# A change to a kernel

A Trainium2 kernel in Tile for eight cores. Each change is traced through the code before it is run; then its result is given, and at the end why.

## The inputs

From the reference program:

~~~python
kernel_name = 'mk_adj_preln_d2_adj_512_ac8174'
_drawn_inputs = setup_float32
def setup_float32(seed: int = 0):
    np.random.seed(seed)
    _w = jnp.asarray
    def _rec_inputs():
        import jax
        import jax.numpy as jnp
        _gk = jax.random.key(0)
        x = -0.0002928 + 1 * jax.random.normal(jax.random.fold_in(_gk, 1), (3327, 512), jnp.float32)
        _a = jax.random.bernoulli(jax.random.fold_in(_gk, 2), 0.00961827, (3327, 3327))
        _a = jnp.logical_or(_a, jnp.eye(3327, dtype=bool))
        _af = _a.astype(jnp.float32)
        adj = _af
        return x, adj
    x, adj = _rec_inputs()
    def _L0_gnn_setup():
        import jax, jax.numpy as jnp
        import numpy as np
        N = 8192
        F_IN = 512
        F_OUT = 512
        DENSITY = 0.01
        key = jax.random.key(0)
        k_x, k_adj, k_w, k_b = jax.random.split(key, 4)
        input_features = jax.random.normal(k_x, (N, F_IN), dtype=jnp.float32)
        adj = (jax.random.uniform(k_adj, (N, N)) < DENSITY).astype(jnp.float32)
        idx = jnp.arange(N)
        adj = adj.at[idx, idx].set(1.0)
        W = jax.random.normal(k_w, (F_IN, F_OUT), dtype=jnp.float32) / np.sqrt(F_IN)
        b = jax.random.normal(k_b, (F_OUT,), dtype=jnp.float32) * 0.01
        return {'input_features': input_features, 'adj': adj, 'W': W, 'b': b}
    _L0_gnn_all = _L0_gnn_setup()
    _L0_gnn_in = {k: v for k, v in _L0_gnn_all.items() if k in ('W', 'b', )}
    del _L0_gnn_all
    def _L1_gnn_setup():
        import jax, jax.numpy as jnp
        import numpy as np
        N_HEADS = 4
        N_HIDDEN = 512
        SLOPE = 0.01
        NEG = -1000000000.0
        key = jax.random.key(0)
        k1, k2, k3, k4 = jax.random.split(key, 4)
        N, F_IN = (8192, 512)
        h = jax.random.normal(k1, (N, F_IN), dtype=jnp.float32)
        W = jax.random.normal(k2, (F_IN, N_HIDDEN * N_HEADS), dtype=jnp.float32) * 0.05
        a = jax.random.normal(k3, (N_HEADS, 2 * N_HIDDEN, 1), dtype=jnp.float32) * 0.05
        adj_mat = jnp.where(jax.random.uniform(k4, (N, N)) < 0.01, 0.0, NEG).astype(jnp.float32)
        return {'h': h, 'adj_mat': adj_mat, 'W': W, 'a': a}
    _L1_gnn_all = _L1_gnn_setup()
    _L1_gnn_in = {k: v for k, v in _L1_gnn_all.items() if k in ('W', 'a', )}
    del _L1_gnn_all
    return {
        "x": x,
        "adj": adj,
        "L0_gnn_W": _L0_gnn_in["W"],
        "L0_gnn_b": _L0_gnn_in["b"],
        "L1_gnn_W": _L1_gnn_in["W"],
        "L1_gnn_a": _L1_gnn_in["a"],
    }
def setup_float32(seed=0):
    import zlib
    import numpy as np
    out = dict(_drawn_inputs(seed))
    spreads = {}
    factors = {'L0_gnn_b': 6.089, 'L1_gnn_a': 5.031}
    for name, (base, spread) in spreads.items():
        noise = np.random.default_rng([zlib.crc32(name.encode()), seed]).standard_normal(out[name].shape)
        drawn = base * np.exp(spread * noise) if base else spread * noise
        out[name] = jnp.asarray(drawn.astype(out[name].dtype))
    for name, factor in factors.items():
        out[name] = (out[name] * factor).astype(out[name].dtype)
    return out
def setup_inputs():
    return {k: jnp.asarray(v).astype(jnp.bfloat16) for k, v in setup_float32(0).items()}
~~~

## The kernel

This version passes the check below.

~~~python
import concourse.bass as bass
import concourse.tile as tile
from concourse import mybir
from concourse.libnrt import (
    PhysicalAddress,
    get_dma_mask_from_physical,
    logical_to_physical_core_id,
)
N = 3327
F = 512
NP = 3328
NT = 26
LI = 416
H = 4
DUP = 3296
STAG = [26, 18, 10, 26]
FP = mybir.dt.float32
BF = mybir.dt.bfloat16
ALU = mybir.AluOpType
ACT = mybir.ActivationFunctionType
AX = mybir.AxisListType
ET = mybir.EngineType
GROUP = [list(range(8))]
PS = [128, 128, 128, 32]
RCLAMP = 1.1420073898156842e26
EPS = 1e-5
def input_shard_spec():
    return {}
def isl(t):
    return slice(128 * t, 128 * t + PS[t])
def kernel(tc, ins, outs):
    nc = tc.nc
    x, adj = ins["x"], ins["adj"]
    W0, b0 = ins["L0_gnn_W"], ins["L0_gnn_b"]
    W1, a1 = ins["L1_gnn_W"], ins["L1_gnn_a"]
    out = outs[0]
    pid = nc.partition_id()
    lrow = nc.s_assert_within(
        3072 + 32 * pid - (pid + 1) // 8, 3072, 3295,
        skip_runtime_bounds_check_because="pid is in range(8)",
    )
    with (
        tc.sbuf_pool(name="sb", bufs=1) as sb,
        tc.sbuf_pool(name="wk", bufs=2) as wk,
        tc.psum_pool(name="pa", bufs=4) as pa,
        tc.psum_pool(name="pb", bufs=4) as pb,
        tc.manual_schedule(engines={ET.PE, ET.DVE, ET.Activation, ET.Pool, ET.SP}),
    ):
        ident = sb.tile([128, 128], BF, name="ident")
        misc = sb.tile([128, 12, F], BF, name="misc")
        xo, w0, wsl = misc[:, 0:4, :], misc[:, 4:8, :], misc[:, 8:12, :]
        s1 = misc[:].rearrange("p t f -> p (t f)")[:, 0 : 13 * LI].rearrange(
            "p (j i) -> p j i", i=LI
        )
        adjn = sb.tile([128, 4, NP], BF, name="adjn")
        ptb = adjn[:].rearrange("p t n -> p (t n)")[:, 0 : NT * LI].rearrange(
            "p (j i) -> p j i", i=LI
        )
        adjp = sb.tile([128, 4, 256], BF, name="adjp")
        xall = sb.tile([128, NT, F], BF, name="xall")
        b2 = sb.tile([2, F], BF, name="b2")
        w1 = sb.tile([128, 4, 2048], BF, name="w1")
        asl = sb.tile([128, F], BF, name="asl")
        at = sb.tile([128, NT, LI], BF, name="at")
        ea = sb.tile([128, NT, LI], BF, name="ea")
        degp = sb.tile([128, NT], FP, name="degp")
        degm = sb.tile([128, 8, 3], FP, name="degm")
        degl = sb.tile([32, 8], FP, name="degl")
        rdeg = sb.tile([128, 4], FP, name="rdeg")
        h1all = sb.tile([128, NT, F], BF, name="h1all")
        waown = sb.tile([128, 4], FP, name="waown")
        waall = sb.tile([128, 8, 4], FP, name="waall")
        wab = sb.tile([128, 4, 8], BF, name="wab")
        wad = sb.tile([128, 4, 8], BF, name="wad")
        wsb = sb.tile([128, 4, H, 128], BF, name="wsb")
        x1 = sb.tile([128, 4, F], FP, name="x1")
        h1 = sb.tile([128, 4, F], BF, name="h1")
        aggT = sb.tile([128, 4, LI], BF, name="aggT")
        hT = sb.tile([128, 4, LI], BF, name="hT")
        downt = sb.tile([128, 4, H], FP, name="downt")
        dall = sb.tile([128, NT, H], FP, name="dall")
        vv = sb.tile([128, NT, H], FP, name="vv")
        vp = sb.tile([128, NT, H], FP, name="vp")
        rr = sb.tile([128, H, LI], BF, name="rr")
        mask = sb.tile([128, 1], FP, name="mask")
        nhalf = sb.tile([128, 4], FP, name="nhalf")
        ones4 = sb.tile([128, 1], BF, name="ones4")
        ones1 = sb.tile([128, 1], BF, name="ones1")
        outo = sb.tile([128, 4, F], BF, name="outo")
        outl = sb.tile([32, 8, F], BF, name="outl")
        mvx = sb.tile([128, NT, 2], FP, name="mvx")
        rsx = sb.tile([128, NT], FP, name="rsx")
        nmx = sb.tile([128, NT], FP, name="nmx")
        hl = sb.tile([128, 4, 2], BF, name="hl")
        hlT = sb.tile([2, LI], BF, name="hlT")
        rsf = sb.tile([128, 4], FP, name="rsf")
        oA = xall[:, 0:16, :].rearrange("p (r t) f -> p r t f", t=2)
        oB = xall[:, 16:24, :]
        def load_adj(c0, c1):
            c1a = min(c1, DUP)
            nc.sync.dma_start(
                out=adjn[:, 0:3, c0:c1a],
                in_=adj[bass.ds(384 * pid, 384), c0:c1a].rearrange("(t p) c -> p t c", p=128),
            )
            nc.sync.dma_start(out=adjn[0:32, 3, c0:c1a], in_=adj[bass.ds(lrow, 32), c0:c1a])
        def load_x(t0, t1):
            nc.sync.dma_start(
                out=xall[:, t0:t1, :],
                in_=x[128 * t0 : 128 * t1, :].rearrange("(t p) f -> p t f", p=128),
            )
        nc.scalar.dma_start(
            out=xall[:, 0:2, :], in_=x[0:256, :].rearrange("(t p) f -> p t f", p=128)
        )
        load_adj(0, 512)
        load_x(2, 4)
        load_adj(512, 1280)
        load_x(4, 8)
        load_adj(1280, 2304)
        load_x(8, 12)
        load_adj(2304, NP)
        nc.sync.dma_start(
            out=adjn[:, 0:3, DUP:NP],
            in_=adj[bass.ds(384 * pid, 384), DUP - 1 : N].rearrange("(t p) c -> p t c", p=128),
        )
        nc.sync.dma_start(
            out=adjn[0:32, 3, DUP:NP], in_=adj[bass.ds(lrow, 32), DUP - 1 : N]
        )
        load_x(12, 18)
        load_x(18, 24)
        nc.sync.dma_start(
            out=wsl,
            in_=W1[:, bass.ds((pid // 2) * 512, 512)].rearrange("(k p) f -> p k f", p=128),
        )
        af = a1[:, :, :].rearrange("h c o -> (h c o)")
        nc.sync.dma_start(
            out=asl[:], in_=af[bass.ds(pid * 512, 512)].unsqueeze(0).to_broadcast([128, F])
        )
        nc.sync.dma_start(out=w0, in_=W0[:, :].rearrange("(k p) f -> p k f", p=128))
        nc.sync.dma_start(
            out=xo[:, 0:3, :],
            in_=x[bass.ds(384 * pid, 384), :].rearrange("(t p) f -> p t f", p=128),
        )
        nc.sync.dma_start(out=xo[0:32, 3, :], in_=x[bass.ds(lrow, 32), :])
        nc.sync.dma_start(out=w1[:], in_=W1[:, :].rearrange("(k p) f -> p k f", p=128))
        def load_x_left():
            for u in range(2):
                nc.gpsimd.dma_start(
                    out=xall[0:112, 24 + u, :],
                    in_=x[3072:3296, :].rearrange("(r u q) f -> u r q f", u=2, q=16)[u],
                )
                nc.gpsimd.dma_start(
                    out=xall[112:128, 24 + u, :], in_=x[3295 + 16 * u : 3311 + 16 * u, :]
                )
            nc.gpsimd.dma_start(out=b2[:], in_=b0[:].unsqueeze(0).to_broadcast([2, F]))
        nc.vector.memset(adjn[32:64, 3, :], 0.0)
        nc.vector.memset(adjn[64:128, 3, :], 0.0)
        nc.vector.memset(ident[:], 1.0)
        nc.vector.memset(mask[:], 1.0)
        nc.vector.memset(nhalf[:], -0.5)
        nc.vector.memset(ones4[:], 4.0)
        nc.vector.memset(ones1[:], 1.0)
        nc.vector.memset(rsf[:], 0.0)
        nc.gpsimd.affine_select(
            out=ident[:], in_=ident[:], compare_op=ALU.is_equal, fill=0.0, base=0,
            pattern=[[-1, 128]], channel_multiplier=1,
        )
        nc.gpsimd.affine_select(
            out=mask[:], in_=mask[:], compare_op=ALU.not_equal, fill=0.0, base=-112,
            pattern=[[0, 1]], channel_multiplier=1,
        )
        def adj_T(jp):
            ps = pb.tile([128, 2, LI], BF, name="pt", tag="pb")
            for jj in range(2):
                jt = 2 * jp + jj
                for t in range(4):
                    p = PS[t]
                    if jt < 24:
                        src = adjn[:, t, 128 * jt : 128 * jt + 128]
                    else:
                        src = adjp[:, t, 128 * (jt - 24) : 128 * (jt - 23)]
                    nc.tensor.matmul(
                        ps[:, jj, isl(t)], lhsT=src, rhs=ident[:, :p],
                        is_transpose=True, start=True, stop=True,
                    )
            return ps
        def adj_evac(jp, ps):
            for jj in range(2):
                jt = 2 * jp + jj
                nc.vector.tensor_scalar(
                    out=at[:, jt, :], in0=ps[:, jj, :], scalar1=0.0, scalar2=0.0,
                    op0=ALU.not_equal, op1=ALU.add, accum_out=degp[:, jt : jt + 1],
                )
            nc.scalar.activation(ea[:, 2 * jp : 2 * jp + 2, :], ps[:], ACT.Exp)
        def x_stats(jp):
            a, b = 2 * jp, 2 * jp + 2
            sts = []
            for jt in range(a, b):
                st = wk.tile([128, 6], FP, name="st")
                nc.vector.bn_stats(out=st[:], in_=xall[:, jt, :])
                sts.append(st)
            for jt in range(a, b):
                nc.vector.bn_aggr(out=mvx[:, jt, :], in_=sts[jt - a][:])
            ve = wk.tile([128, 2], FP, name="ve")
            nc.vector.tensor_scalar_add(ve[:], mvx[:, a:b, 1], EPS)
            nc.gpsimd.tensor_tensor(out=rsx[:, a:b], in0=ve[:], in1=nhalf[:, 0:2], op=ALU.pow)
            nc.vector.tensor_scalar_mul(nmx[:, a:b], mvx[:, a:b, 0], -1.0)
            nc.gpsimd.tensor_tensor(
                out=nmx[:, a:b], in0=nmx[:, a:b], in1=rsx[:, a:b], op=ALU.mult
            )
        def x_norm(jp):
            for jt in (2 * jp, 2 * jp + 1):
                nc.scalar.activation(
                    xall[:, jt, :], xall[:, jt, :], ACT.Relu,
                    bias=nmx[:, jt : jt + 1], scale=rsx[:, jt : jt + 1],
                )
        acc = [pa.tile([128, 4, PS[t]], FP, name="acc", tag="pa") for t in range(3)]
        acl = pa.tile([128, 144], FP, name="acl", tag="pa")
        acc.append(acl[:, 0:128].rearrange("p (k i) -> p k i", k=4))
        rsp = acl[:, 128:132]
        def mm(jt, t):
            for k in range(4):
                nc.tensor.matmul(
                    acc[t][:, k, :], lhsT=xall[:, jt, 128 * k : 128 * k + 128],
                    rhs=at[:, jt, isl(t)], start=(jt == 0 and k == 0),
                    stop=(jt == NT - 1 and k == 3), skip_group_check=True,
                )
        def rowsum(jt):
            for t in range(4):
                p = PS[t]
                nc.tensor.matmul(
                    rsp[:p, t : t + 1], lhsT=at[:, jt, isl(t)], rhs=ones1[:],
                    start=False, stop=(jt == NT - 1), skip_group_check=True,
                )
        def step(s):
            if s < 13:
                if s == 12:
                    for t in range(4):
                        nc.vector.tensor_copy(
                            adjp[:, t, :].rearrange("p (u r q) -> p u r q", u=2, q=16),
                            adjn[:, t, 3072:3328].rearrange(
                                "p (r u q) -> p u r q", u=2, q=16
                            ),
                        )
                ps = adj_T(s)
                x_stats(s)
                if s > 0:
                    x_norm(s - 1)
                adj_evac(s, ps)
                if s == 12:
                    nc.vector.tensor_scalar_mul(at[:, 24, :], at[:, 24, :], mask[:])
                    nc.gpsimd.tensor_scalar_mul(ea[:, 24, :], ea[:, 24, :], mask[:])
            elif s == 13:
                x_norm(12)
            if s >= 3:
                for jt in (2 * s - 6, 2 * s - 5):
                    for t in (0, 3, 1, 2):
                        if jt < STAG[t]:
                            mm(jt, t)
                if s in (8, 11, 14):
                    for jt in range((0, 8, 16)[s // 3 - 2], (8, 16, 26)[s // 3 - 2]):
                        rowsum(jt)
        PRE = 5
        for s in range(PRE):
            step(s)
        load_x_left()
        collective_outs = [h1all[:], waall[:], degm[:], degl[:], dall[:]]
        with tc.collective(replica_groups=GROUP, shared_outs=collective_outs, sems=7) as cc:
            s_wa, s_deg, s_h0, s_h1, s_h2, s_h3, s_d = cc.sems
            def bcast(o, i, sem, **kw):
                return cc.remote_dma_broadcast_einops(o, i, remote_sem=sem, **kw)
            for s in range(PRE, 16):
                step(s)
                if s == 9:
                    for k in range(4):
                        nc.vector.scalar_tensor_tensor(
                            out=outo[:, k, :], in0=wsl[:, k, :], scalar=1.0, in1=asl[:],
                            op0=ALU.mult, op1=ALU.mult, accum_out=waown[:, k : k + 1],
                        )
                    inc = bcast(waall[:], waown[:], s_wa, repeat="R p f -> S p R f")
                    cc.wait_inc(s_wa, inc, acquire=[waall[:]])
                if s == 11:
                    nc.vector.tensor_copy(wab[:], waall[:].rearrange("p r k -> p k r"))
                    wdst = waall[:].rearrange("p (h s) k -> p k h s", s=2)
                    nc.vector.tensor_copy(wad[:, :, 0:4], wdst[:, :, :, 1])
                    wlo = wk.tile([128, 4, 4], FP, name="wlo")
                    nc.vector.tensor_tensor(
                        out=wlo[:], in0=wdst[:, :, :, 1], in1=wad[:, :, 0:4], op=ALU.subtract
                    )
                    nc.vector.tensor_copy(wad[:, :, 4:8], wlo[:])
                if s == 12:
                    inc = bcast(
                        degm[:], degp[:, 0:24], s_deg, rearrange="R p (S t) -> S p R t"
                    )
                    for u in range(2):
                        inc += bcast(
                            degl[16 * u : 16 * u + 16, :].unsqueeze(2),
                            degp[:, 24 + u : 25 + u], s_deg,
                            rearrange="R (S p) c -> S p R c",
                        )
                    cc.wait_inc(s_deg, inc, acquire=[degm[:], degl[:]])
                if s == 13:
                    for h in range(H):
                        nc.gpsimd.tensor_copy(
                            wsb[:, :, h, :],
                            wab[:, :, 2 * h : 2 * h + 1].to_broadcast([128, 4, 128]),
                        )
            nc.vector.tensor_copy(rsf[:, 0:3], rsp[:, 0:3])
            nc.vector.tensor_copy(rsf[0:32, 3:4], rsp[0:32, 3:4])
            nc.vector.tensor_copy(hl[:, :, 0], rsf[:])
            nc.vector.tensor_tensor(
                out=hl[:, :, 1], in0=rsf[:], in1=hl[:, :, 0], op=ALU.subtract
            )
            dg = wk.tile([128, 4], FP, name="dg")
            nc.vector.tensor_reduce(
                out=dg[:, 0:3], in_=degm[:].rearrange("p r t -> p t r"), axis=AX.X, op=ALU.add
            )
            nc.vector.tensor_reduce(out=dg[0:32, 3:4], in_=degl[:], axis=AX.X, op=ALU.add)
            nc.vector.reciprocal(rdeg[:, 0:3], dg[:, 0:3])
            nc.vector.reciprocal(rdeg[0:32, 3:4], dg[0:32, 3:4])
            def fin(t):
                for jt in range(STAG[t], NT):
                    mm(jt, t)
                nc.scalar.copy(aggT[:, :, isl(t)], acc[t][:, :, :])
            def bias_rows():
                hp = pb.tile([2, LI], BF, name="hp", tag="pb")
                for t in range(4):
                    p = PS[t]
                    nc.tensor.transpose(hp[:, isl(t)], hl[:p, t, :], ident[:p, :p])
                nc.vector.tensor_copy(hlT[:], hp[:])
            lnb = {}
            def lin0_mm(t):
                p = PS[t]
                ps = pb.tile([128, F], FP, name="pw", tag="pb")
                for k in range(4):
                    nc.tensor.matmul(
                        ps[:p], lhsT=aggT[:, k, isl(t)], rhs=w0[:, k, :],
                        start=(k == 0), stop=False,
                    )
                nc.tensor.matmul(ps[:p], lhsT=hlT[:, isl(t)], rhs=b2[:], start=False, stop=True)
                nc.vector.scalar_tensor_tensor(
                    out=x1[:p, t, :], in0=ps[:p], scalar=rdeg[:p, t : t + 1],
                    in1=xo[:p, t, :], op0=ALU.mult, op1=ALU.add,
                )
            def lin0_ln(t):
                p = PS[t]
                st = wk.tile([128, 6], FP, name="st")
                mv = wk.tile([128, 2], FP, name="mv")
                ve = wk.tile([128, 1], FP, name="ve1")
                rs = wk.tile([128, 1], FP, name=f"rs1{t}")
                nm = wk.tile([128, 1], FP, name=f"nm1{t}")
                nc.vector.bn_stats(out=st[:p], in_=x1[:p, t, :])
                nc.vector.bn_aggr(out=mv[:p], in_=st[:p])
                nc.vector.tensor_scalar_add(ve[:p], mv[:p, 1:2], EPS)
                nc.gpsimd.tensor_tensor(out=rs[:p], in0=ve[:p], in1=nhalf[:p, 0:1], op=ALU.pow)
                nc.vector.tensor_scalar_mul(nm[:p], mv[:p, 0:1], -1.0)
                nc.gpsimd.tensor_tensor(out=nm[:p], in0=nm[:p], in1=rs[:p], op=ALU.mult)
                lnb[t] = (rs, nm)
            def lin0_out(t):
                p = PS[t]
                rs, nm = lnb[t]
                nc.scalar.activation(
                    h1[:p, t, :], x1[:p, t, :], ACT.Relu, bias=nm[:p], scale=rs[:p]
                )
                if t == 3:
                    inc = 0
                    for u in range(2):
                        inc += bcast(
                            h1all[:, 24 + u, :], h1[16 * u : 16 * u + 16, 3, :],
                            s_h3, repeat="R p f -> S (R p) f",
                        )
                    cc.wait_inc(s_h3, inc, acquire=[h1all[:, 24:26, :]])
                else:
                    sem = [s_h0, s_h1, s_h2][t]
                    dst = h1all[:, 0:24, :].rearrange("p (r t) f -> p r t f", r=8)[:, :, t, :]
                    inc = bcast(dst, h1[:, t, :], sem, repeat="R p f -> S p R f")
                    cc.wait_inc(sem, inc, acquire=[dst])
            def proj(t):
                p = PS[t]
                ps = pb.tile([128, 4, 128], BF, name="tp", tag="pb")
                for k in range(4):
                    nc.tensor.transpose(
                        ps[:, k, :p], h1[:p, t, 128 * k : 128 * k + 128], ident[:p, :p]
                    )
                nc.scalar.copy(hT[:, :, isl(t)], ps[:, :, :p])
                dp = pb.tile([128, 8], FP, name="dp", tag="pb")
                for k in range(4):
                    nc.tensor.matmul(
                        dp[:p], lhsT=hT[:, k, isl(t)], rhs=wad[:, k, :],
                        start=(k == 0), stop=(k == 3),
                    )
                dlo = wk.tile([128, 4], FP, name="dlo")
                nc.vector.tensor_copy(dlo[:p], dp[:p, 4:8])
                nc.vector.tensor_tensor(
                    out=downt[:p, t, :], in0=dp[:p, 0:4], in1=dlo[:p], op=ALU.add
                )
            fin(0)
            fin(3)
            bias_rows()
            lin0_mm(0)
            lin0_ln(0)
            fin(1)
            lin0_mm(3)
            lin0_ln(3)
            lin0_out(0)
            fin(2)
            lin0_mm(1)
            lin0_ln(1)
            lin0_out(3)
            lin0_mm(2)
            lin0_ln(2)
            lin0_out(1)
            proj(0)
            proj(3)
            lin0_out(2)
            proj(1)
            proj(2)
            inc = bcast(
                dall[:, 0:24, :].rearrange("p (r t) h -> p r (t h)", r=8),
                downt[:, 0:3, :].rearrange("p t h -> p (t h)"),
                s_d, repeat="R p f -> S p R f",
            )
            for u in range(2):
                inc += bcast(
                    dall[:, 24 + u, :], downt[16 * u : 16 * u + 16, 3, :],
                    s_d, repeat="R p f -> S (R p) f",
                )
            cc.wait_inc(s_d, inc, acquire=[dall[:]])
        dm = wk.tile([128, 4], BF, name="dm")
        nc.vector.tensor_reduce(
            out=dm[:], in_=dall[:].rearrange("p t h -> p h t"), axis=AX.X, op=ALU.max
        )
        sps = []
        for h in range(H):
            sp = pa.tile([128, LI], FP, name="sp", tag="pa")
            for k in range(4):
                nc.tensor.matmul(
                    sp[:], lhsT=wsb[:, k, h, :], rhs=hT[:, k, :], start=(k == 0), stop=(k == 3)
                )
            sps.append(sp)
        dbp = pb.tile([128, H, 128], FP, name="dbp", tag="pb")
        for h in range(H):
            nc.tensor.matmul(
                dbp[:, h, :], lhsT=dm[:, h : h + 1].to_broadcast([128, 128]), rhs=ident[:],
                start=True, stop=True,
            )
        dmx = wk.tile([128, 4], FP, name="dmx")
        nc.vector.tensor_reduce(out=dmx[:], in_=dbp[:], axis=AX.X, op=ALU.max)
        dd = wk.tile([128, NT, H], FP, name="dd")
        nc.vector.tensor_tensor(
            out=dd[:], in0=dall[:], in1=dmx[:].unsqueeze(1).to_broadcast([128, NT, H]),
            op=ALU.subtract,
        )
        dz = wk.tile([128, 4], FP, name="dz")
        nc.vector.tensor_scalar_mul(dz[:], dmx[:], 0.99)
        nc.scalar.activation(vv[:], dd[:], ACT.Exp)
        nc.scalar.activation(vp[:], dd[:], ACT.Exp, scale=0.01)
        for h in range(H):
            nc.scalar.activation(
                rr[:, h, :], sps[h][:], ACT.Exp, bias=dz[:, h : h + 1], scale=0.99
            )
        def clamp(h):
            nc.vector.tensor_scalar_min(rr[:, h, :], rr[:, h, :], RCLAMP)
        clamp(0)
        def pgen(h):
            pt = at if h % 2 == 0 else ptb
            for j0 in range(0, NT, 2):
                for jt in range(j0, j0 + 2):
                    nc.vector.tensor_scalar(
                        out=pt[:, jt, :], in0=rr[:, h, :], scalar1=vv[:, jt, h : h + 1],
                        scalar2=vp[:, jt, h : h + 1], op0=ALU.mult, op1=ALU.max,
                    )
                nc.vector.tensor_tensor(
                    out=pt[:, j0 : j0 + 2, :], in0=pt[:, j0 : j0 + 2, :],
                    in1=ea[:, j0 : j0 + 2, :], op=ALU.mult,
                )
            return pt
        def tree(pt):
            nc.vector.tensor_tensor(out=s1, in0=pt[:, 0:13], in1=pt[:, 13:26], op=ALU.add)
            nc.vector.tensor_tensor(
                out=s1[:, 0:6], in0=s1[:, 0:6], in1=s1[:, 6:12], op=ALU.add
            )
            nc.vector.tensor_tensor(
                out=s1[:, 0:3], in0=s1[:, 0:3], in1=s1[:, 3:6], op=ALU.add
            )
        def den():
            dn = pb.tile([128, 4], FP, name="dn", tag="pb")
            rden = wk.tile([128, 4], FP, name="rden")
            for t in range(4):
                p = PS[t]
                for n, kk in enumerate((0, 1, 2, 12)):
                    nc.tensor.matmul(
                        dn[:p, t : t + 1], lhsT=s1[:, kk, isl(t)], rhs=ones4[:],
                        start=(n == 0), stop=(n == 3),
                    )
            nc.vector.reciprocal(rden[:, 0:3], dn[:, 0:3])
            nc.vector.reciprocal(rden[0:32, 3:4], dn[0:32, 3:4])
            return rden
        def wout_mm(h, t, gt):
            p = PS[t]
            ps = pb.tile([128, F], FP, name="po", tag="pb")
            for k in range(4):
                nc.tensor.matmul(
                    ps[:p], lhsT=gt[:, k, isl(t)], rhs=w1[:, k, 512 * h : 512 * h + 512],
                    start=(k == 0), stop=(k == 3),
                )
            return ps
        def wout_add(h, t, ps, rden):
            p = PS[t]
            dst = outo if h == H - 1 else x1
            nc.vector.scalar_tensor_tensor(
                out=dst[:p, t, :], in0=ps[:p], scalar=rden[:p, t : t + 1],
                in1=x1[:p, t, :], op0=ALU.mult, op1=ALU.add,
            )
        def main_ft(pt, k, gt):
            ps = pa.tile([128, LI], FP, name="pg", tag="pa")
            for jt in range(NT):
                nc.tensor.matmul(
                    ps[:], lhsT=h1all[:, jt, 128 * k : 128 * k + 128],
                    rhs=pt[:, jt, :], start=(jt == 0), stop=(jt == NT - 1),
                )
            nc.scalar.copy(gt[:, k, :], ps[:])
        JO = [3 * r + t for t in range(2) for r in range(8)] + [24, 25] + [
            3 * r + 2 for r in range(8)
        ]
        pt0 = at
        def pgen_pair(h, pt, ja, jb):
            for jt in (ja, jb):
                nc.vector.tensor_scalar(
                    out=pt[:, jt, :], in0=rr[:, h, :], scalar1=vv[:, jt, h : h + 1],
                    scalar2=vp[:, jt, h : h + 1], op0=ALU.mult, op1=ALU.max,
                )
                nc.vector.tensor_tensor(
                    out=pt[:, jt, :], in0=pt[:, jt, :], in1=ea[:, jt, :], op=ALU.mult
                )
        def main_jt(h, pt, extra):
            gt = wk.tile([128, 4, LI], BF, name="gt")
            pgs = [pa.tile([128, LI], FP, name="pg", tag="pa") for _ in range(4)]
            for i in range(0, NT, 2):
                pgen_pair(h, pt, JO[i], JO[i + 1])
                extra(i)
                if i < 20:
                    for jt in (JO[i], JO[i + 1]):
                        for k in range(4):
                            nc.tensor.matmul(
                                pgs[k][:], lhsT=h1all[:, jt, 128 * k : 128 * k + 128],
                                rhs=pt[:, jt, :], start=(jt == JO[0]), stop=False,
                            )
            for k in range(4):
                for jt in JO[20:]:
                    nc.tensor.matmul(
                        pgs[k][:], lhsT=h1all[:, jt, 128 * k : 128 * k + 128],
                        rhs=pt[:, jt, :], start=False, stop=(jt == JO[-1]),
                    )
                nc.scalar.copy(gt[:, k, :], pgs[k][:])
            return gt
        g0 = main_jt(0, at, lambda i: clamp(i // 2 - 1) if i in (4, 6, 8) else None)
        g1 = main_jt(1, ptb, lambda i: None)
        tree(at)
        rden = den()
        pss = [wout_mm(0, t, g0) for t in range(4)]
        p2 = pgen(2)
        for t in range(4):
            wout_add(0, t, pss[t], rden)
        tree(ptb)
        g2 = wk.tile([128, 4, LI], BF, name="gt")
        for k in range(3):
            main_ft(p2, k, g2)
        rden = den()
        pss = [wout_mm(1, t, g1) for t in range(4)]
        pts = [at, ptb, p2, pgen(3)]
        for t in range(4):
            wout_add(1, t, pss[t], rden)
        main_ft(p2, 3, g2)
        prev = g2
        tree(p2)
        pt = pts[3]
        gt = wk.tile([128, 4, LI], BF, name="gt")
        def piece(c0, c1, ks):
            ps = pa.tile([128, len(ks), c1 - c0], FP, name="pp", tag="pa")
            for n, k in enumerate(ks):
                for jt in range(NT):
                    nc.tensor.matmul(
                        ps[:, n, :], lhsT=h1all[:, jt, 128 * k : 128 * k + 128],
                        rhs=pt[:, jt, c0:c1], start=(jt == 0), stop=(jt == NT - 1),
                    )
            nc.scalar.copy(gt[:, ks[0] : ks[-1] + 1, c0:c1], ps[:])
        piece(0, 256, (0, 1))
        rden = den()
        for t in range(4):
            ps = wout_mm(2, t, prev)
            wout_add(2, t, ps, rden)
        tree(pt)
        piece(0, 256, (2, 3))
        rden = den()
        piece(256, 384, (0, 1, 2, 3))
        for t in (0, 1):
            ps = wout_mm(3, t, gt)
            wout_add(3, t, ps, rden)
        piece(384, 416, (0, 1, 2, 3))
        for t in (2, 3):
            ps = wout_mm(3, t, gt)
            wout_add(3, t, ps, rden)
        with tc.collective(
            replica_groups=GROUP, shared_outs=[xall[:, 0:24, :], outl[:]], sems=3
        ) as cc:
            sA, sB, sC = cc.sems
            for arm in tc.SwitchCoreId([ET.Pool, ET.SP]):
                rank = arm.logical % 8
                node = arm.node_id_4
                root_l = arm.logical - rank
                root = logical_to_physical_core_id(root_l, node, trn_type="TRN2")
                if rank == 0:
                    inc = 0
                    for r in range(1, 8):
                        me = logical_to_physical_core_id(root_l + r, node, trn_type="TRN2")
                        inc += bin(get_dma_mask_from_physical(me, root)).count("1")
                    cc.wait_entry_barrier(synchronizes=[xall[:, 0:24, :], outl[:]])
                    o3 = out[0:3072, :].rearrange("(r t p) f -> p r t f", p=128, t=3)
                    cc.wait_inc(sA, inc, acquire=[oA])
                    cc.wait_inc(sB, inc, acquire=[oB])
                    cc.wait_inc(sC, inc, acquire=[outl[:]])
                    nc.sync.dma_start(out=o3[:, 0, 0:2], in_=outo[:, 0:2, :])
                    for t in range(2):
                        nc.sync.dma_start(out=o3[:, 1:8, t], in_=oA[:, 1:8, t])
                    nc.sync.dma_start(out=o3[:, 0, 2], in_=outo[:, 2, :])
                    nc.sync.dma_start(out=out[3072:3104, :], in_=outo[0:32, 3, :])
                    nc.sync.dma_start(out=o3[:, 1:8, 2], in_=oB[:, 1:8])
                    nc.sync.dma_start(
                        out=out[3104:3296, :].rearrange("(r p) f -> p r f", p=32),
                        in_=outl[:, 1:7, :],
                    )
                    nc.sync.dma_start(out=out[3296:3327, :], in_=outl[1:32, 7, :])
                else:
                    tgt = PhysicalAddress.from_phys(root, node_id=node)
                    how = dict(
                        pid=tgt.pnc, routing_id=tgt.rid,
                        dma_engine_mask=get_dma_mask_from_physical(arm.pa.phys, root),
                    )
                    cc.remote_dma(oA[:, rank], outo[:, 0:2, :], remote_sem=sA, **how)
                    cc.remote_dma(oB[:, rank], outo[:, 2, :], remote_sem=sB, **how)
                    cc.remote_dma(outl[:, rank, :], outo[0:32, 3, :], remote_sem=sC, **how)
~~~

## The check

Each version is built for the chip and then run in the instruction-level simulator with its race detector on. The run must end, and the outputs must be finite and agree with the reference within bounds. A version can fail by a data race, a semaphore race, a deadlock, NaN or inf, wrong values, a read of memory that it has not written, or a refusal by the build. The simulator fills memory that was never written with NaN and refuses most reads of bytes that still belong to an earlier tile. Tile gives a tile its slot at its first write; tiles of one tag take their slots in the order in which the code first writes them, while other ready work may be reordered; a deadlock over slots is found when the kernel is built. The race detector takes semaphore waits and drains, with what follows from them, as order. Queue order serves between TensorE's matmuls and transposes, except in the row-tile case below; on another engine it does not order a compute instruction's write after an earlier compute instruction's read, whatever the distance. It also counts as data races, when nothing orders them, two engines on one PSUM bank and 32-partition quadrant, reads included; two matmuls from different row tiles of one tiling mode into one bank and quadrant; and two Pool instructions in which different Q7 cores both read or both write the same 16 partitions, the cores being counted from each operand's start partition. A wait on an engine's compute instruction covers its earlier compute instructions. Most reads of SBUF or PSUM bytes last written under another tensor's name are refused, padding included.

## Change 1, to the kernel above

~~~diff
--- before.py
+++ after.py
@@ -13,7 +13,6 @@
 LI = 416
 H = 4
 DUP = 3296
-STAG = [26, 18, 10, 26]
 FP = mybir.dt.float32
 BF = mybir.dt.bfloat16
 ALU = mybir.AluOpType
@@ -88,9 +87,10 @@
         ones1 = sb.tile([128, 1], BF, name="ones1")
         outo = sb.tile([128, 4, F], BF, name="outo")
         outl = sb.tile([32, 8, F], BF, name="outl")
-        mvx = sb.tile([128, NT, 2], FP, name="mvx")
-        rsx = sb.tile([128, NT], FP, name="rsx")
-        nmx = sb.tile([128, NT], FP, name="nmx")
+        mvx = sb.tile([128, 4, 2], FP, name="mvx")
+        rsx = sb.tile([128, 4], FP, name="rsx")
+        nmx = sb.tile([128, 4], FP, name="nmx")
+        rsa = sb.tile([128, 4, 3], FP, name="rsa")
         hl = sb.tile([128, 4, 2], BF, name="hl")
         hlT = sb.tile([2, LI], BF, name="hlT")
         rsf = sb.tile([128, 4], FP, name="rsf")
@@ -103,21 +103,14 @@
                 in_=adj[bass.ds(384 * pid, 384), c0:c1a].rearrange("(t p) c -> p t c", p=128),
             )
             nc.sync.dma_start(out=adjn[0:32, 3, c0:c1a], in_=adj[bass.ds(lrow, 32), c0:c1a])
-        def load_x(t0, t1):
-            nc.sync.dma_start(
-                out=xall[:, t0:t1, :],
-                in_=x[128 * t0 : 128 * t1, :].rearrange("(t p) f -> p t f", p=128),
-            )
-        nc.scalar.dma_start(
-            out=xall[:, 0:2, :], in_=x[0:256, :].rearrange("(t p) f -> p t f", p=128)
-        )
-        load_adj(0, 512)
-        load_x(2, 4)
-        load_adj(512, 1280)
-        load_x(4, 8)
-        load_adj(1280, 2304)
-        load_x(8, 12)
-        load_adj(2304, NP)
+        nc.sync.dma_start(
+            out=xo[:, 0:3, :],
+            in_=x[bass.ds(384 * pid, 384), :].rearrange("(t p) f -> p t f", p=128),
+        )
+        nc.sync.dma_start(out=xo[0:32, 3, :], in_=x[bass.ds(lrow, 32), :])
+        load_adj(0, 768)
+        load_adj(768, 2048)
+        load_adj(2048, NP)
         nc.sync.dma_start(
             out=adjn[:, 0:3, DUP:NP],
             in_=adj[bass.ds(384 * pid, 384), DUP - 1 : N].rearrange("(t p) c -> p t c", p=128),
@@ -125,33 +118,18 @@
         nc.sync.dma_start(
             out=adjn[0:32, 3, DUP:NP], in_=adj[bass.ds(lrow, 32), DUP - 1 : N]
         )
-        load_x(12, 18)
-        load_x(18, 24)
-        nc.sync.dma_start(
-            out=wsl,
-            in_=W1[:, bass.ds((pid // 2) * 512, 512)].rearrange("(k p) f -> p k f", p=128),
-        )
-        af = a1[:, :, :].rearrange("h c o -> (h c o)")
-        nc.sync.dma_start(
-            out=asl[:], in_=af[bass.ds(pid * 512, 512)].unsqueeze(0).to_broadcast([128, F])
-        )
-        nc.sync.dma_start(out=w0, in_=W0[:, :].rearrange("(k p) f -> p k f", p=128))
-        nc.sync.dma_start(
-            out=xo[:, 0:3, :],
-            in_=x[bass.ds(384 * pid, 384), :].rearrange("(t p) f -> p t f", p=128),
-        )
-        nc.sync.dma_start(out=xo[0:32, 3, :], in_=x[bass.ds(lrow, 32), :])
-        nc.sync.dma_start(out=w1[:], in_=W1[:, :].rearrange("(k p) f -> p k f", p=128))
-        def load_x_left():
-            for u in range(2):
-                nc.gpsimd.dma_start(
-                    out=xall[0:112, 24 + u, :],
-                    in_=x[3072:3296, :].rearrange("(r u q) f -> u r q f", u=2, q=16)[u],
-                )
-                nc.gpsimd.dma_start(
-                    out=xall[112:128, 24 + u, :], in_=x[3295 + 16 * u : 3311 + 16 * u, :]
-                )
+        def load_weights():
             nc.gpsimd.dma_start(out=b2[:], in_=b0[:].unsqueeze(0).to_broadcast([2, F]))
+            nc.gpsimd.dma_start(out=w0, in_=W0[:, :].rearrange("(k p) f -> p k f", p=128))
+            nc.gpsimd.dma_start(
+                out=wsl,
+                in_=W1[:, bass.ds((pid // 2) * 512, 512)].rearrange("(k p) f -> p k f", p=128),
+            )
+            af = a1[:, :, :].rearrange("h c o -> (h c o)")
+            nc.gpsimd.dma_start(
+                out=asl[:], in_=af[bass.ds(pid * 512, 512)].unsqueeze(0).to_broadcast([128, F])
+            )
+            nc.gpsimd.dma_start(out=w1[:], in_=W1[:, :].rearrange("(k p) f -> p k f", p=128))
         nc.vector.memset(adjn[32:64, 3, :], 0.0)
         nc.vector.memset(adjn[64:128, 3, :], 0.0)
         nc.vector.memset(ident[:], 1.0)
@@ -191,121 +169,92 @@
                     op0=ALU.not_equal, op1=ALU.add, accum_out=degp[:, jt : jt + 1],
                 )
             nc.scalar.activation(ea[:, 2 * jp : 2 * jp + 2, :], ps[:], ACT.Exp)
-        def x_stats(jp):
-            a, b = 2 * jp, 2 * jp + 2
-            sts = []
-            for jt in range(a, b):
-                st = wk.tile([128, 6], FP, name="st")
-                nc.vector.bn_stats(out=st[:], in_=xall[:, jt, :])
-                sts.append(st)
-            for jt in range(a, b):
-                nc.vector.bn_aggr(out=mvx[:, jt, :], in_=sts[jt - a][:])
-            ve = wk.tile([128, 2], FP, name="ve")
-            nc.vector.tensor_scalar_add(ve[:], mvx[:, a:b, 1], EPS)
-            nc.gpsimd.tensor_tensor(out=rsx[:, a:b], in0=ve[:], in1=nhalf[:, 0:2], op=ALU.pow)
-            nc.vector.tensor_scalar_mul(nmx[:, a:b], mvx[:, a:b, 0], -1.0)
-            nc.gpsimd.tensor_tensor(
-                out=nmx[:, a:b], in0=nmx[:, a:b], in1=rsx[:, a:b], op=ALU.mult
-            )
-        def x_norm(jp):
-            for jt in (2 * jp, 2 * jp + 1):
-                nc.scalar.activation(
-                    xall[:, jt, :], xall[:, jt, :], ACT.Relu,
-                    bias=nmx[:, jt : jt + 1], scale=rsx[:, jt : jt + 1],
-                )
-        acc = [pa.tile([128, 4, PS[t]], FP, name="acc", tag="pa") for t in range(3)]
-        acl = pa.tile([128, 144], FP, name="acl", tag="pa")
-        acc.append(acl[:, 0:128].rearrange("p (k i) -> p k i", k=4))
-        rsp = acl[:, 128:132]
+        acc = [pa.tile([128, 4, PS[t]], FP, name="acc", tag="pa") for t in range(4)]
         def mm(jt, t):
             for k in range(4):
                 nc.tensor.matmul(
                     acc[t][:, k, :], lhsT=xall[:, jt, 128 * k : 128 * k + 128],
                     rhs=at[:, jt, isl(t)], start=(jt == 0 and k == 0),
-                    stop=(jt == NT - 1 and k == 3), skip_group_check=True,
-                )
-        def rowsum(jt):
+                    stop=(jt == 25 and k == 3), skip_group_check=True,
+                )
+        nc.vector.memset(mvx[:], 1.0)
+        for t in range(4):
+            p = PS[t]
+            st = wk.tile([128, 6], FP, name="st")
+            nc.vector.bn_stats(out=st[:p], in_=xo[:p, t, :])
+            nc.vector.bn_aggr(out=mvx[:p, t, :], in_=st[:p])
+        ve4 = wk.tile([128, 4], FP, name="ve4")
+        nc.vector.tensor_scalar_add(ve4[:], mvx[:, :, 1], EPS)
+        nc.vector.tensor_scalar_mul(nmx[:], mvx[:, :, 0], -1.0)
+        nc.gpsimd.tensor_tensor(out=rsx[:], in0=ve4[:], in1=nhalf[:], op=ALU.pow)
+        nc.gpsimd.tensor_tensor(out=nmx[:], in0=nmx[:], in1=rsx[:], op=ALU.mult)
+        for t in range(4):
+            p = PS[t]
+            nc.scalar.activation(
+                h1[:p, t, :], xo[:p, t, :], ACT.Relu,
+                bias=nmx[:p, t : t + 1], scale=rsx[:p, t : t + 1],
+            )
+        collective_outs = [xall[:], h1all[:], waall[:], degm[:], degl[:], dall[:]]
+        with tc.collective(replica_groups=GROUP, shared_outs=collective_outs, sems=11) as cc:
+            s_wa, s_deg, s_h0, s_h1, s_h2, s_h3, s_d = cc.sems[0:7]
+            s_x = cc.sems[7:11]
+            def bcast(o, i, sem, **kw):
+                return cc.remote_dma_broadcast_einops(o, i, remote_sem=sem, **kw)
+            def bcast_rows(big, mine, t, sem):
+                if t == 3:
+                    inc = 0
+                    for u in range(2):
+                        inc += bcast(
+                            big[:, 24 + u, :], mine[16 * u : 16 * u + 16, 3, :],
+                            sem, repeat="R p f -> S (R p) f",
+                        )
+                    cc.wait_inc(sem, inc, acquire=[big[:, 24:26, :]])
+                else:
+                    dst = big[:, 0:24, :].rearrange("p (r t) f -> p r t f", r=8)[:, :, t, :]
+                    inc = bcast(dst, mine[:, t, :], sem, repeat="R p f -> S p R f")
+                    cc.wait_inc(sem, inc, acquire=[dst])
             for t in range(4):
-                p = PS[t]
-                nc.tensor.matmul(
-                    rsp[:p, t : t + 1], lhsT=at[:, jt, isl(t)], rhs=ones1[:],
-                    start=False, stop=(jt == NT - 1), skip_group_check=True,
-                )
-        def step(s):
-            if s < 13:
-                if s == 12:
+                bcast_rows(xall, h1, t, s_x[t])
+            load_weights()
+            for jp in range(13):
+                if jp == 12:
                     for t in range(4):
                         nc.vector.tensor_copy(
                             adjp[:, t, :].rearrange("p (u r q) -> p u r q", u=2, q=16),
-                            adjn[:, t, 3072:3328].rearrange(
-                                "p (r u q) -> p u r q", u=2, q=16
-                            ),
+                            adjn[:, t, 3072:3328].rearrange("p (r u q) -> p u r q", u=2, q=16),
                         )
-                ps = adj_T(s)
-                x_stats(s)
-                if s > 0:
-                    x_norm(s - 1)
-                adj_evac(s, ps)
-                if s == 12:
-                    nc.vector.tensor_scalar_mul(at[:, 24, :], at[:, 24, :], mask[:])
-                    nc.gpsimd.tensor_scalar_mul(ea[:, 24, :], ea[:, 24, :], mask[:])
-            elif s == 13:
-                x_norm(12)
-            if s >= 3:
-                for jt in (2 * s - 6, 2 * s - 5):
-                    for t in (0, 3, 1, 2):
-                        if jt < STAG[t]:
-                            mm(jt, t)
-                if s in (8, 11, 14):
-                    for jt in range((0, 8, 16)[s // 3 - 2], (8, 16, 26)[s // 3 - 2]):
-                        rowsum(jt)
-        PRE = 5
-        for s in range(PRE):
-            step(s)
-        load_x_left()
-        collective_outs = [h1all[:], waall[:], degm[:], degl[:], dall[:]]
-        with tc.collective(replica_groups=GROUP, shared_outs=collective_outs, sems=7) as cc:
-            s_wa, s_deg, s_h0, s_h1, s_h2, s_h3, s_d = cc.sems
-            def bcast(o, i, sem, **kw):
-                return cc.remote_dma_broadcast_einops(o, i, remote_sem=sem, **kw)
-            for s in range(PRE, 16):
-                step(s)
-                if s == 9:
-                    for k in range(4):
-                        nc.vector.scalar_tensor_tensor(
-                            out=outo[:, k, :], in0=wsl[:, k, :], scalar=1.0, in1=asl[:],
-                            op0=ALU.mult, op1=ALU.mult, accum_out=waown[:, k : k + 1],
-                        )
-                    inc = bcast(waall[:], waown[:], s_wa, repeat="R p f -> S p R f")
-                    cc.wait_inc(s_wa, inc, acquire=[waall[:]])
-                if s == 11:
-                    nc.vector.tensor_copy(wab[:], waall[:].rearrange("p r k -> p k r"))
-                    wdst = waall[:].rearrange("p (h s) k -> p k h s", s=2)
-                    nc.vector.tensor_copy(wad[:, :, 0:4], wdst[:, :, :, 1])
-                    wlo = wk.tile([128, 4, 4], FP, name="wlo")
-                    nc.vector.tensor_tensor(
-                        out=wlo[:], in0=wdst[:, :, :, 1], in1=wad[:, :, 0:4], op=ALU.subtract
-                    )
-                    nc.vector.tensor_copy(wad[:, :, 4:8], wlo[:])
-                if s == 12:
-                    inc = bcast(
-                        degm[:], degp[:, 0:24], s_deg, rearrange="R p (S t) -> S p R t"
-                    )
-                    for u in range(2):
-                        inc += bcast(
-                            degl[16 * u : 16 * u + 16, :].unsqueeze(2),
-                            degp[:, 24 + u : 25 + u], s_deg,
-                            rearrange="R (S p) c -> S p R c",
-                        )
-                    cc.wait_inc(s_deg, inc, acquire=[degm[:], degl[:]])
-                if s == 13:
-                    for h in range(H):
-                        nc.gpsimd.tensor_copy(
-                            wsb[:, :, h, :],
-                            wab[:, :, 2 * h : 2 * h + 1].to_broadcast([128, 4, 128]),
-                        )
-            nc.vector.tensor_copy(rsf[:, 0:3], rsp[:, 0:3])
-            nc.vector.tensor_copy(rsf[0:32, 3:4], rsp[0:32, 3:4])
+                ps = adj_T(jp)
+                adj_evac(jp, ps)
+            nc.vector.tensor_scalar_mul(at[:, 24, :], at[:, 24, :], mask[:])
+            nc.vector.tensor_scalar_mul(ea[:, 24, :], ea[:, 24, :], mask[:])
+            inc = bcast(degm[:], degp[:, 0:24], s_deg, rearrange="R p (S t) -> S p R t")
+            for u in range(2):
+                inc += bcast(
+                    degl[16 * u : 16 * u + 16, :].unsqueeze(2),
+                    degp[:, 24 + u : 25 + u], s_deg, rearrange="R (S p) c -> S p R c",
+                )
+            cc.wait_inc(s_deg, inc, acquire=[degm[:], degl[:]])
+            junk = outo[:].rearrange("p t f -> p (t f)")
+            for n, (c0, c1) in enumerate(((0, 2048), (2048, DUP), (DUP + 1, NP))):
+                for t in range(4):
+                    nc.vector.tensor_scalar(
+                        out=junk[:, 0 : c1 - c0], in0=adjn[:, t, c0:c1], scalar1=0.0,
+                        scalar2=0.0, op0=ALU.not_equal, op1=ALU.add,
+                        accum_out=rsa[:, t, n : n + 1],
+                    )
+            nc.vector.tensor_reduce(out=rsf[:], in_=rsa[:], axis=AX.X, op=ALU.add)
+            for k in range(4):
+                nc.vector.scalar_tensor_tensor(
+                    out=outo[:, k, :], in0=wsl[:, k, :], scalar=1.0, in1=asl[:],
+                    op0=ALU.mult, op1=ALU.mult, accum_out=waown[:, k : k + 1],
+                )
+            inc = bcast(waall[:], waown[:], s_wa, repeat="R p f -> S p R f")
+            cc.wait_inc(s_wa, inc, acquire=[waall[:]])
+            G0 = [3 * r for r in range(8)]
+            JR = [3 * r + 1 for r in range(8)] + [3 * r + 2 for r in range(8)] + [24, 25]
+            for jt in G0:
+                for t in range(4):
+                    mm(jt, t)
             nc.vector.tensor_copy(hl[:, :, 0], rsf[:])
             nc.vector.tensor_tensor(
                 out=hl[:, :, 1], in0=rsf[:], in1=hl[:, :, 0], op=ALU.subtract
@@ -318,7 +267,7 @@
             nc.vector.reciprocal(rdeg[:, 0:3], dg[:, 0:3])
             nc.vector.reciprocal(rdeg[0:32, 3:4], dg[0:32, 3:4])
             def fin(t):
-                for jt in range(STAG[t], NT):
+                for jt in JR:
                     mm(jt, t)
                 nc.scalar.copy(aggT[:, :, isl(t)], acc[t][:, :, :])
             def bias_rows():
@@ -361,19 +310,21 @@
                 nc.scalar.activation(
                     h1[:p, t, :], x1[:p, t, :], ACT.Relu, bias=nm[:p], scale=rs[:p]
                 )
-                if t == 3:
-                    inc = 0
-                    for u in range(2):
-                        inc += bcast(
-                            h1all[:, 24 + u, :], h1[16 * u : 16 * u + 16, 3, :],
-                            s_h3, repeat="R p f -> S (R p) f",
-                        )
-                    cc.wait_inc(s_h3, inc, acquire=[h1all[:, 24:26, :]])
-                else:
-                    sem = [s_h0, s_h1, s_h2][t]
-                    dst = h1all[:, 0:24, :].rearrange("p (r t) f -> p r t f", r=8)[:, :, t, :]
-                    inc = bcast(dst, h1[:, t, :], sem, repeat="R p f -> S p R f")
-                    cc.wait_inc(sem, inc, acquire=[dst])
+                bcast_rows(h1all, h1, t, [s_h0, s_h1, s_h2, s_h3][t])
+            def wa_prep():
+                nc.vector.tensor_copy(wab[:], waall[:].rearrange("p r k -> p k r"))
+                wdst = waall[:].rearrange("p (h s) k -> p k h s", s=2)
+                nc.vector.tensor_copy(wad[:, :, 0:4], wdst[:, :, :, 1])
+                wlo = wk.tile([128, 4, 4], FP, name="wlo")
+                nc.vector.tensor_tensor(
+                    out=wlo[:], in0=wdst[:, :, :, 1], in1=wad[:, :, 0:4], op=ALU.subtract
+                )
+                nc.vector.tensor_copy(wad[:, :, 4:8], wlo[:])
+                for h in range(H):
+                    nc.gpsimd.tensor_copy(
+                        wsb[:, :, h, :],
+                        wab[:, :, 2 * h : 2 * h + 1].to_broadcast([128, 4, 128]),
+                    )
             def proj(t):
                 p = PS[t]
                 ps = pb.tile([128, 4, 128], BF, name="tp", tag="pb")
@@ -382,6 +333,8 @@
                         ps[:, k, :p], h1[:p, t, 128 * k : 128 * k + 128], ident[:p, :p]
                     )
                 nc.scalar.copy(hT[:, :, isl(t)], ps[:, :, :p])
+            def proj_d(t):
+                p = PS[t]
                 dp = pb.tile([128, 8], FP, name="dp", tag="pb")
                 for k in range(4):
                     nc.tensor.matmul(
@@ -394,26 +347,31 @@
                     out=downt[:p, t, :], in0=dp[:p, 0:4], in1=dlo[:p], op=ALU.add
                 )
             fin(0)
+            bias_rows()
             fin(3)
-            bias_rows()
             lin0_mm(0)
+            lin0_mm(3)
             lin0_ln(0)
+            lin0_out(0)
             fin(1)
-            lin0_mm(3)
             lin0_ln(3)
-            lin0_out(0)
-            fin(2)
+            wa_prep()
+            lin0_out(3)
+            proj(0)
+            proj(3)
             lin0_mm(1)
             lin0_ln(1)
-            lin0_out(3)
+            proj_d(0)
+            proj_d(3)
+            lin0_out(1)
+            fin(2)
+            proj(1)
             lin0_mm(2)
             lin0_ln(2)
-            lin0_out(1)
-            proj(0)
-            proj(3)
+            proj_d(1)
             lin0_out(2)
-            proj(1)
             proj(2)
+            proj_d(2)
             inc = bcast(
                 dall[:, 0:24, :].rearrange("p (r t) h -> p r (t h)", r=8),
                 downt[:, 0:3, :].rearrange("p t h -> p (t h)"),
~~~

### Trace

1. Hunks in order.
 - `STAG` goes.
 - `mvx`, `rsx`, `nmx` shrink from 26 tiles to 4; `rsa` [128,4,3] is added.
 - The loads: `xo` first, `adjn` in three column blocks, no loads into `xall`; weights move to `load_weights()` on the Pool queue.
 - `x_stats`, `x_norm`, `rowsum`, `step` and `acl`/`rsp` go; `acc` becomes four `pa` tiles.
 - Each core normalises its own `xo` into `h1` and broadcasts `h1` into `xall` on `s_x[0..3]`; the collective has 11 semaphores and `xall[:]` among its outputs.
 - Row sums come from `adjn` on VectorE through `junk` (a view of `outo`) and `rsa`; the `ea` mask moves to VectorE.
 - `mm` runs over `G0`, then `JR` in `fin`. `wa_prep`, `proj_d` and the tail order are new.

2. Names. `STAG`, `rsp`, `x_norm` and `load_x_left` have no remaining use: `fin` uses `JR`, and the two `rsp` copies are deleted. `ones1` is still set and merely unused. `af` is used only in `load_weights`. These close.

3. Does `xall` get the same rows as before? For t<3, the destination is `"p (r t) f -> p r t f", r=8` at t, so rank r fills tile 3r+t with rows 384r+128t+p, which is 128(3r+t)+p. For t=3, `mine[16*u:16*u+16, 3, :]` goes to partition 16R+q of tile 24+u. The old load put row 3072+32r+16u+q there for r<7, and row 3295+16u+q at partitions 112 to 127. Rank 7's `lrow` is 3072+224-1 = 3295, so they match. All 128 partitions of 26 tiles are covered.

4. Statistics. `mvx` is set to 1.0 over 128 partitions, then `bn_aggr` writes `[:p, t, :]`. Unwritten rows of t=3 hold mean 1 and variance 1, so `ve4`, `rsx` and `nmx` are defined and finite. `st` is read as `[:p]` after being written as `[:p]`. The activation and broadcasts read only `xo[:p]` and `h1[:p]`; partitions 32 to 127 of slot 3 are never read. `nhalf` is [128,4], equal to the shape of `rsx`. Both Pool ops start at partition 0 in every operand, so each Q7 core keeps its own partitions.

5. `h1` is now sent twice. `bcast_rows(xall, h1, t, s_x[t])` reads it by DMA, and `lin0_out(t)` later writes `h1[:p, t, :]` on ScalarE. The passing code never rewrote a broadcast source, so this is new. Can the activation overtake the read? The wait on `s_x[t]` counts arrivals on this core, not the reads for all peers. The order must come from the tracked access of `h1` as the broadcast's input: all sends are traced, and write-after-read on a tile yields a wait. The implementation of `remote_dma_broadcast_einops` is not printed. Ordinary dependency tracking of its input closes this, with some residual doubt.

6. Remote writes into `xall` start the collective. Nothing local wrote `xall` earlier, and it is listed in `shared_outs`, as `h1all` is. `acquire=[dst]` makes the later `mm` reads depend on arrival. Each of `s_x[0..3]` serves one t only; for t=3 both sends are summed into one wait. No two waits share a semaphore. The final collective rewrites `xall[:, 0:24, :]` at the root.

7. Can a wait stop the cores? Each core sends tile t and then waits for t, in the same order everywhere; the data sent depends only on local `xo`. Even with the waits on the Pool queue, `load_weights` then follows and depends on nothing later. The degree, `waall` and `h1all` exchanges are also send before wait. No cycle appears.

8. Weights on the Pool queue. `w0`, `wsl` and `w1` have matching dtypes, so no cast. Row runs are 1 KiB (4 KiB for `w1`), 512 per load: far below a ring of 16 KiB per partition over 16 partitions. `pid` in `bass.ds((pid // 2) * 512, 512)` is now used on Pool instead of SP; `pid` comes from `nc.partition_id()` without an engine, so lowering per engine is expected but not printed. `wsl` and `asl` are written before the multiply that makes `waown`; `b2`, `w0` and `w1` before their matmuls.

9. PSUM. The three large `acc` tiles plus [128,4,32] use four `pa` slots, as before. `start` is true at jt=0, k=0, the first of `G0`. The Trainium skill's PSUM page states that this clears the bits of the whole bank over the written quadrants, so k=1..3 overwrite first, then accumulate. Middle trip jt=12 adds. `JR` ends with 24, 25, so `stop` lands on jt=25, k=3. `G0` and `JR` together are 8+18 = 26 distinct tiles. The M dimension is the 128 features, so all quadrants are cleared.

10. Row sums. The `adjn` layout: columns 0 to 3295 raw, columns 3296 to 3327 hold adj columns 3295 to 3326. The ranges (0,2048), (2048,3296), (3297,3328) skip the duplicate at 3296: 2048+1248+31 = 3327. `load_adj` over 768, 2048, 3328 leaves no gap, and the DUP loads fill the last 32. Partitions 32 to 127 of slot 3 are zeroed by the memsets, so `rsa` is wholly written. `junk` holds exactly 2048 bf16. Sums are fp32 integers, so the accumulator loses nothing. Slot 3 of `rsf` is zero above 32, which matches the former memset.

11. `outo` is written by `junk`, then by the `waown` multiply, all on VectorE; final rows are written in head 3 before being sent. `adjn` is overwritten as `ptb` only in head 1, after these reads, and tracked.

12. Masks. `degp` is taken in `adj_evac` before `at[:, 24, :]` is masked, as before; matmuls follow the mask. `ea` is masked on VectorE by an fp32 [128,1] scalar, which is legal, after the `Exp` write.

13. Tail. `wa_prep` follows the `waall` wait and precedes each `proj_d`. `proj(t)` follows `lin0_out(t)`, so it transposes the second contents of `h1`. `lin0_mm(0)` and `lin0_mm(3)` follow `fin(0)`, `bias_rows`, `fin(3)`; each `pw` is evacuated at once, so four `pb` slots never hold a live chain. `rs1{t}` and `nm1{t}` have separate tags. `downt` is complete for t=0..3 before its send.

14. Space: the shrunk `mvx`, `rsx` and `nmx` outweigh `rsa`. Eleven semaphores plus Tile's own stay below the 256 on the core that the Trainium skill's overview gives, of which some are reserved.

15. The forecast is a pass. The riskiest access is the rewrite of `h1` by ScalarE while broadcasts may still read it; it is closed by the broadcast naming `h1` as its input, which dependency tracking orders. Second is `pid` on the Pool queue, with nothing printed against it.

Verdict before the run: it passes the check (chance of passing: 75 in 100).

### Result

The version passed the check.

## Why change 1 passed

A near version failed with a data race:

~~~text
concourse.bass_interp.WorkerRaceCondition: Worker process crashed during simulation: 1 (exit code 1), 2 (exit code 1), 3 (exit code 1), 4 (exit code 1), 5 (exit code 1), 6 (exit code 1), 7 (exit code 1), 8 (exit code 1)
Worker 1 raised bass_rust.RaceCondition: Multi-core race on h1all_129: prior op issued by core 0, current op issued by core 1 (detected on core 0)
WRITE(h1all_129) without proper synchronization with prior op WRITE(h1all_129) which is core 0 DVE instruction #55, but this WRITE is only synchronized with core 0 DVE instructions through #49.
[cut]
~~~

From that version to this one:

~~~diff
--- before.py
+++ after.py
@@ -235,5 +235,5 @@
                 )
             cc.wait_inc(s_deg, inc, acquire=[degm[:], degl[:]])
-            junk = h1all[:].rearrange("p t f -> p (t f)")
+            junk = outo[:].rearrange("p t f -> p (t f)")
             for n, (c0, c1) in enumerate(((0, 2048), (2048, DUP), (DUP + 1, NP))):
                 for t in range(4):
~~~

The row-sum pass needs a scratch output for its `nc.vector.tensor_scalar` instructions, and the version passes because that scratch is a buffer no peer writes at that point: `junk = outo[:].rearrange("p t f -> p (t f)")`. `outo` is absent from `collective_outs`; later it is written only by this core and read as a source of sends and stores.

The near version put `junk` in `h1all`, which stands in `collective_outs`. There core 0's VectorE writes the first 2048 elements of each partition of `h1all`, while every peer pushes its own `h1` tiles into core 0's `h1all` through `bcast_rows(h1all, h1, t, ...)`. A peer's t=0 send depends on the peer's own work and on exchanges core 0 has already fed. The message says this: core 1's WRITE of `h1all_129` is synchronized with core 0 DVE instructions only through #49, while the prior WRITE is #55. No other VectorE instruction writes `h1all`, so #55 is one of the `junk` writes. Counted from 1 in code order, #49 is the last `adj_evac`, which feeds the degree send, and #55 is the fourth `junk` write, the last to reach elements 1536 to 2047; those are tile 3, where core 1 pushes its t=0 rows.

Core 0's degree sends precede `junk` in the code and do not depend on it, so they cannot cover it. `cc.wait_inc` declares a count and holds this core's later uses of the acquired buffer; it does nothing to delay a peer's write after a local scratch write. With `outo` the scratch writes, the `waown` multiply and the later head-3 rows are all local and tracked.

On a chip. No chip run of this version is shown, and a pass in the simulator leaves that open.

The trace in hindsight. Step 11 reaches the deciding line, though it only orders `outo` locally and never says that a peer-written scratch would race; step 6 comes nearest, noting that nothing local wrote `xall` earlier, without extending it to `h1all`. Step 15 called the `h1` rewrite riskiest, and step 5 closed it on unprinted broadcast tracking; the pass settles that for the simulator. Step 8 guessed at the lowering of `pid` on Pool; the build accepted it. Step 7 treats `cc.wait_inc` as a wait in each core's order; by default it executes nothing, and later uses of the acquired buffers wait, so a cycle could arise through those uses. Step 11's "only in head 1" is loose: `pgen(3)` writes `ptb` again, later still. One clause of step 13 is false: "each `pw` is evacuated at once, so four `pb` slots never hold a live chain"; a `pw` does hold a live matmul chain until its `scalar_tensor_tensor`, and the true point is that this reader follows it without needing another `pb` slot.

To carry over. When a change adds scratch writes inside a collective, check whether the scratch lies in a buffer named in `shared_outs`: a peer's push is ordered after a local compute instruction only where some exchange or signal that the push follows depends on that instruction, on a later compute instruction of the same engine or on a later drain of that engine.
